# A change to a kernel

A Trainium2 kernel in Tile for eight cores. Each change is traced through the code before it is run; then its result is given, and at the end why.

## The inputs

From the reference program:

~~~python
kernel_name = 'mk_seq_postln_d1_jaxref_r4_942cfd'
~~~

The reference program's inputs, by name, type and shape, before any split over the cores:

~~~text
L0_attn_x: bfloat16 [4, 2048, 256]
L0_attn_sin: bfloat16 [1369, 16]
L0_attn_cos: bfloat16 [1369, 16]
L0_attn_w_qkv: bfloat16 [256, 768]
L0_attn_b_qkv: bfloat16 [768]
L0_attn_w_proj: bfloat16 [256, 256]
L0_attn_b_proj: bfloat16 [256]
L0_ffn_w_gate: bfloat16 [704, 256]
L0_ffn_w_up: bfloat16 [704, 256]
L0_ffn_w_down: bfloat16 [256, 704]
~~~

## The kernel

This version passes the check below.

~~~python
import concourse.bass as bass
import concourse.tile as tile
from concourse import mybir
from concourse.masks import make_identity
F32 = mybir.dt.float32
BF16 = mybir.dt.bfloat16
I32 = mybir.dt.int32
ALU = mybir.AluOpType
ACTF = mybir.ActivationFunctionType
AX = mybir.AxisListType
N_TOK, C, H, DH = 2048, 256, 16, 16
N_ROPE = 1369
PREFIX = N_TOK - N_ROPE
OWN = N_TOK // 2
INTER = 704
GROUP = [list(range(8))]
ALL = ("core_a", "core_b", "hbm")
def input_shard_spec():
    return {
        "L0_attn_x": (("core_a", "core_b"), None, None),
        "L0_ffn_w_gate": (ALL, None),
        "L0_ffn_w_up": (ALL, None),
        "L0_ffn_w_down": (ALL, None),
    }
def kernel(tc, ins, outs):
    nc = tc.nc
    x = ins["L0_attn_x"]
    cos, sin = ins["L0_attn_cos"], ins["L0_attn_sin"]
    w_qkv, b_qkv = ins["L0_attn_w_qkv"], ins["L0_attn_b_qkv"]
    w_proj, b_proj = ins["L0_attn_w_proj"], ins["L0_attn_b_proj"]
    w_gate, w_up, w_down = ins["L0_ffn_w_gate"], ins["L0_ffn_w_up"], ins["L0_ffn_w_down"]
    out = outs[0]
    V, S, G, T, SY = nc.vector, nc.scalar, nc.gpsimd, nc.tensor, nc.sync
    from contextlib import ExitStack
    with ExitStack() as es:
        pool = lambda **k: es.enter_context(tc.tile_pool(**k))
        cst = pool(name="cst", bufs=1)
        dram = pool(name="dram", bufs=1, space=bass.MemoryType.DRAM)
        wk = pool(name="wk", bufs=2)
        pP = pool(name="pP", bufs=14)
        psS = es.enter_context(tc.psum_pool(name="psS", bufs=3))
        psO = es.enter_context(tc.psum_pool(name="psO", bufs=1))
        psM = es.enter_context(tc.psum_pool(name="psM", bufs=1))
        pid = SY.partition_id()
        half = pid % 2
        vpid = V.partition_id()
        vhalf = vpid % 2
        csn = cst.tile([128, 2, 16, DH], BF16, name="csn")
        V.memset(csn[:, 0], 1.0)
        V.memset(csn[:, 1], 0.0)
        p0, j0 = PREFIX // 16, PREFIX % 16
        for i, src in ((0, cos), (1, sin)):
            S.dma_start(
                out=csn[p0 + 1 : 128, i],
                in_=src[16 - j0 : N_ROPE, :].rearrange("(p j) d -> p j d", j=16),
            )
            S.dma_start(out=csn[p0 : p0 + 1, i, j0:16, :], in_=src[0 : 16 - j0, :].unsqueeze(0))
        xn = cst.tile([128, 16, C], BF16, name="xn")
        xv = x[0, :, :].rearrange("(p j) c -> p j c", j=16)
        wqkv = cst.tile([128, 2, 3 * C], BF16, name="wqkv")
        wv_ = w_qkv[:, :].rearrange("(c p) n -> p c n", p=128)
        for q in range(4):
            hf = half if q < 2 else (1 - half)
            SY.dma_start(
                out=xn[:, q * 4 : q * 4 + 4, :],
                in_=xv[:, bass.ds(hf * 8 + (q % 2) * 4, 4), :],
            )
            if q == 0:
                S.dma_start(out=wqkv[:, :, 0 : 2 * C], in_=wv_[:, :, 0 : 2 * C])
        bqkv = cst.tile([1, 3 * C], BF16, name="bqkv")
        S.dma_start(out=bqkv[:], in_=b_qkv[:].unsqueeze(0))
        S.dma_start(out=wqkv[:, :, 2 * C : 3 * C], in_=wv_[:, :, 2 * C : 3 * C])
        bv_bc = cst.tile([128, C], BF16, name="bv_bc")
        SY.dma_start(out=bv_bc[:], in_=b_qkv[2 * C : 3 * C].partition_broadcast(128))
        bp_bc = cst.tile([128, C], BF16, name="bp_bc")
        SY.dma_start(out=bp_bc[:], in_=b_proj[:].partition_broadcast(128))
        wp = cst.tile([128, 2, C], BF16, name="wp")
        SY.dma_start(out=wp[:], in_=w_proj[:, :].rearrange("(c p) n -> p c n", p=128))
        wgu = cst.tile([88, 2, C], BF16, name="wgu")
        SY.dma_start(out=wgu[:, 0, :], in_=w_gate[:, :])
        SY.dma_start(out=wgu[:, 1, :], in_=w_up[:, :])
        wd = cst.tile([32, INTER], BF16, name="wd")
        SY.dma_start(out=wd[:], in_=w_down[:, :])
        es.enter_context(tc.manual_schedule(engines={
            mybir.EngineType.PE, mybir.EngineType.Activation, mybir.EngineType.DVE, mybir.EngineType.Pool}))
        ident = cst.tile([128, 128], BF16, name="ident")
        make_identity(nc, ident[:])
        identf = cst.tile([128, 128], F32, name="identf")
        one1 = cst.tile([1, 1], BF16, name="one1")
        G.memset(one1[:], 1.0)
        warm = cst.tile([1, 1], F32, name="warm")
        S.activation(warm[:], one1[:], ACTF.Exp)
        mhalf = cst.tile([128, 8], F32, name="mhalf")
        xT = [cst.tile([128, 2, 512], BF16, name=f"xT{i}") for i in range(4)]
        Tt = [cst.tile([128, 512], BF16, name=f"Tt{i}") for i in range(4)]
        KT = [[cst.tile([128, 512], BF16, name=f"KT{h}_{i}") for i in range(4)] for h in range(4)]
        QT = [[cst.tile([128, 512], BF16, name=f"QT{h}_{i}") for i in range(2)] for h in range(4)]
        vA = [cst.tile([128, 4, H, 32], BF16, name=f"vA{i}") for i in range(4)]
        tn = [cst.tile([128, 4, 4, 2, DH], BF16, name=f"tn{i}") for i in range(4)]
        bx = cst.tile([128, 8, C], F32, name="bx")
        bias_row = cst.tile([1, 2, H, 32], BF16, name="bias_row")
        wQK = [cst.tile([128, 2, H, 32], BF16, name=f"wqk{i}") for i in range(2)]
        bqk = cst.tile([128, 8], F32, name="bqk")
        def spread(eng, dst, src):
            eng.tensor_copy(dst[..., 0:16], src)
            eng.tensor_scalar(out=dst[..., 16:24], in0=src[..., 8:16], scalar1=-1.0, scalar2=0.0, op0=ALU.mult, op1=ALU.add)
            eng.tensor_copy(dst[..., 24:32], src[..., 0:8])
        for i in range(2):
            b_ = bqkv[:, i * C : (i + 1) * C].rearrange("p (h d) -> p h d", d=DH)
            d_ = bias_row[:, i]
            G.tensor_copy(d_[:, :, 0:16], b_)
            G.tensor_scalar(out=d_[:, :, 16:24], in0=b_[:, :, 8:16], scalar1=-1.0, scalar2=0.0, op0=ALU.mult, op1=ALU.add)
            G.tensor_copy(d_[:, :, 24:32], b_[:, :, 0:8])
        G.tensor_copy(identf[:], ident[:])
        G.memset(mhalf[:], -0.5)
        for k in range(4):
            G.memset(vA[k][:, :, :, 16:32], 0.0)
            G.memset(vA[k][:, :, :, 16:17], 1.0)
        def w_prep(i):
            for c in range(2):
                src = wqkv[:, c, i * C : (i + 1) * C].rearrange("p (h d) -> p h d", d=DH)
                d_ = wQK[i][:, c]
                V.tensor_copy(d_[:, :, 0:16], src)
                V.tensor_scalar(out=d_[:, :, 16:24], in0=src[:, :, 8:16], scalar1=-1.0, scalar2=None, op0=ALU.mult)
                V.tensor_copy(d_[:, :, 24:32], src[:, :, 0:8])
        dup = cst.tile([128, 4, 2, DH], BF16, name="dup")
        idv = ident[:].rearrange("p (g e d) -> p g e d", g=4, e=2)
        for e in range(2):
            V.tensor_tensor(out=dup[:, :, e, :], in0=idv[:, :, 0, :], in1=idv[:, :, 1, :], op=ALU.add)
        def psum(slot, shape, dt, name):
            if slot == "S":
                return psS.tile(shape, dt, name=name, tag="S")
            return psM.tile(shape, dt, name=name, tag="M")
        def tn_build(pc):
            hf = vhalf if pc < 2 else (1 - vhalf)
            for i in range(2):
                V.tensor_copy(
                    tn[pc][:, :, :, i, :],
                    csn[:, i, bass.ds(hf * 8 + (pc % 2) * 4, 4), :].unsqueeze(2).to_broadcast([128, 4, 4, DH]),
                )
        def do_T(pc, eng, slot="S"):
            ps = psum(slot, [128, 4, 128], BF16, "tps")
            for j in range(4):
                T.transpose(ps[:, j, :], tn[pc][:, j].rearrange("p g i d -> p (g i d)"), ident[:])
            f = S.copy if eng == "S" else V.tensor_copy
            f(Tt[pc][:], ps[:].rearrange("p j t -> p (j t)"))
        def do_xT(pc, eng, slot="S"):
            ps = psum(slot, [128, 2, 4, 128], BF16, "xps")
            for j in range(4):
                for c in range(2):
                    T.transpose(ps[:, c, j, :], xn[:, pc * 4 + j, c * 128 : c * 128 + 128], ident[:])
            f = S.copy if eng == "S" else V.tensor_copy
            f(xT[pc][:], ps[:].rearrange("p c j t -> p c (j t)"))
        def qk_mm(i, hg, pc, slot):
            ps = psum(slot, [128, 512], F32, "qkps")
            for c in range(2):
                T.matmul(
                    ps[:], lhsT=wQK[i][:, c, hg * 4 : hg * 4 + 4, :].rearrange("p h e -> p (h e)"),
                    rhs=xT[pc][:, c, :], start=(c == 0), stop=(c == 1),
                )
            return ps
        def do_K(hg, pc, slot="M"):
            ps = qk_mm(1, hg, pc, slot)
            V.scalar_tensor_tensor(
                out=KT[hg][pc][:], in0=ps[:], scalar=bqk[:, 4 + hg : 5 + hg], in1=Tt[pc][:], op0=ALU.add, op1=ALU.mult
            )
        def gen_Q(hg, pc, slot="M", eng="V"):
            yield ("M", 0.6)
            ps = qk_mm(0, hg, pc, slot)
            qq = wk.tile([128, 512], BF16, name="qq", tag="qq")
            V.scalar_tensor_tensor(
                out=qq[:], in0=ps[:], scalar=bqk[:, hg : hg + 1], in1=Tt[pc][:], op0=ALU.add, op1=ALU.mult
            )
            yield ("M", 0.6)
            ps2 = psum(slot, [128, 512], F32, "qdps")
            T.matmul(ps2[:], lhsT=dup[:].rearrange("p g e d -> p (g e d)"), rhs=qq[:], start=True, stop=True)
            (S.copy if eng == "S" else V.tensor_copy)(QT[hg][pc][:], ps2[:])
        def do_TX(pc):
            ps = psS.tile([128, 2, 1024], BF16, name="txps", tag="S")
            for j in range(4):
                T.transpose(ps[:, 0, j * 128 : j * 128 + 128], tn[pc][:, j].rearrange("p g i d -> p (g i d)"), ident[:])
            for j in range(4):
                for c in range(2):
                    o = (c * 4 + j) * 128
                    T.transpose(ps[:, 1, o : o + 128], xn[:, pc * 4 + j, c * 128 : c * 128 + 128], ident[:])
            V.tensor_copy(Tt[pc][:], ps[:, 0, 0:512])
            V.tensor_copy(xT[pc][:], ps[:, 1].rearrange("p (c t) -> p c t", c=2))
        def do_V4(pc):
            ps = psS.tile([128, 4, C], F32, name="vps", tag="S")
            for j in range(4):
                for c in range(2):
                    T.matmul(
                        ps[:, j], lhsT=xT[pc][:, c, j * 128 : j * 128 + 128],
                        rhs=wqkv[:, c, 2 * C : 3 * C], start=(c == 0), stop=(c == 1),
                    )
            V.tensor_tensor(
                out=vA[pc][:, :, :, 0:16], in0=ps[:].rearrange("p j (h d) -> p j h d", d=DH),
                in1=bv_bc[:].rearrange("p (h d) -> p h d", d=DH).unsqueeze(1).to_broadcast([128, 4, H, DH]), op=ALU.add,
            )
        us = lambda n: (70 + n) / 960.0
        def gen_quant(src, dst, P, nb, tg, half_scale=False):
            n = nb * 16
            yield ("D", us(n) + 0.4)
            am = wk.tile([P, nb], F32, name="am" + tg, tag="am" + tg)
            sc = wk.tile([P, nb], F32, name="sc" + tg, tag="sc" + tg)
            rc = wk.tile([P, nb], F32, name="rc" + tg, tag="rc" + tg)
            v = wk.tile([P, nb, 16], F32, name="v" + tg, tag="v" + tg)
            m = wk.tile([P, nb, 16], F32, name="m" + tg, tag="m" + tg)
            bc = lambda t: t[:].unsqueeze(2).to_broadcast([P, nb, 16])
            V.tensor_reduce(out=am[:], in_=src, axis=AX.X, op=ALU.max, apply_absolute_value=True)
            V.tensor_scalar(out=sc[:], in0=am[:], scalar1=(1.0 / 6.0) * (1 + 4e-7), scalar2=1e-12, op0=ALU.mult, op1=ALU.max)
            V.reciprocal(rc[:], sc[:])
            yield ("D", us(n) + us(n / 2))
            V.tensor_tensor(out=v[:], in0=src, in1=bc(rc), op=ALU.mult)
            V.tensor_scalar(out=m[:].bitcast(I32), in0=v[:].bitcast(I32), scalar1=0x7F800000, scalar2=None, op0=ALU.bitwise_and)
            yield ("D", us(n) + us(n / 2))
            V.tensor_scalar(out=m[:], in0=m[:], scalar1=1.0, scalar2=1.5 * 2.0**22, op0=ALU.max, op1=ALU.mult)
            V.tensor_tensor(out=v[:], in0=v[:], in1=m[:], op=ALU.add)
            yield ("D", 2 * us(n))
            V.tensor_tensor(out=v[:], in0=v[:], in1=m[:], op=ALU.subtract)
            if half_scale:
                V.tensor_scalar(out=sc[:], in0=sc[:], scalar1=0.5, scalar2=None, op0=ALU.mult)
            V.tensor_tensor(out=dst, in0=v[:], in1=bc(sc), op=ALU.mult)
        blk = lambda ap: ap.rearrange("p (b e) -> p b e", e=16)
        mine = cst.tile([128, 544], BF16, name="mine")
        every = cst.tile([128, 8, 544], BF16, name="every")
        DB = [(0, 128), (128, 256), (256, 352), (352, 480), (480, 608), (608, 704)]
        def gen_weights():
            gq = cst.tile([88, 2, C], BF16, name="gq")
            dq = cst.tile([32, INTER], BF16, name="dq")
            for i in range(2):
                yield from gen_quant(blk(wgu[:, i, :]), blk(gq[:, i, :]), 88, 16, "x", half_scale=(i == 1))
            yield from gen_quant(blk(wd[:]), blk(dq[:]), 32, 44, "h")
            yield ("M", 0.7)
            ps = psM.tile([128, 544], BF16, name="wps", tag="M")
            for i in range(2):
                for c in range(2):
                    T.transpose(ps[:, (i * 2 + c) * 88 : (i * 2 + c + 1) * 88], gq[:, i, c * 128 : c * 128 + 128], ident[0:88, 0:88])
            for c, (a, b) in enumerate(DB):
                T.transpose(ps[0 : b - a, 352 + c * 32 : 384 + c * 32], dq[:, a:b], ident[0:32, 0:32])
            V.memset(mine[96:128, :], 0.0)
            V.tensor_copy(mine[:, 0:352], ps[:, 0:352])
            for c, (a, b) in enumerate(DB):
                V.tensor_copy(mine[0 : b - a, 352 + c * 32 : 384 + c * 32], ps[0 : b - a, 352 + c * 32 : 384 + c * 32])
            with tc.collective(replica_groups=GROUP, shared_outs=[every[:]], sems=1) as cc:
                (recv,) = cc.sems
                cc.remote_dma_broadcast_einops(every[:], mine[:], remote_sem=recv, repeat="R p f -> S p R f")
                cc.wait_inc(recv, 16, acquire=[every[:]])
        CH = [(0, 256), (256, 256), (512, 256), (768, 128), (896, 128)]
        steps = []
        for ci, (q0, Q) in enumerate(CH):
            KS = 512 // Q
            for hg in range(4):
                for ktg in range(16 // KS):
                    for pr in range(2):
                        steps.append((ci, q0, Q, hg, ktg * KS, KS, pr))
        NP = len(steps) // 2
        oT = psO.tile([128, 2, 256], F32, name="oT", tag="O")
        sts, Ps, ops, onat = {}, {}, {}, {}
        def emit_S(i):
            if i >= len(steps):
                return
            ci, q0, Q, hg, kt0, KS, pr = steps[i]
            s = psS.tile([128, 2, 512], F32, name="sT", tag="S")
            qc = q0 % 512
            for k in range(KS):
                for gi in range(2):
                    r = 32 * (2 * pr + gi)
                    kt = kt0 + k
                    T.matmul(
                        s[:, gi, k * Q : (k + 1) * Q],
                        lhsT=KT[hg][kt // 4][r : r + 32, (kt % 4) * 128 : (kt % 4) * 128 + 128],
                        rhs=QT[hg][q0 // 512][r : r + 32, qc : qc + Q], start=True, stop=True,
                    )
            sts[i] = s
        def emit_E(i):
            p = pP.tile([128, 2, 512], BF16, name="pT", tag="P")
            S.activation(p[:], sts.pop(i)[:], ACTF.Exp, scale=0.25)
            Ps[i] = p
        def emit_PV(g):
            ci, q0, Q, hg, kt0, KS, _ = steps[2 * g]
            if kt0 == 0:
                ops[ci, hg] = oT[:, (ci * 4 + hg) % 2]
            o = ops[ci, hg]
            for k in range(KS):
                for pr in range(2):
                    p = Ps[2 * g + pr]
                    for gi in range(2):
                        h4 = 2 * pr + gi
                        kt = kt0 + k
                        T.matmul(
                            o[32 * h4 : 32 * h4 + 32, 0:Q], lhsT=vA[kt // 4][:, kt % 4, hg * 4 + h4, :],
                            rhs=p[:, gi, k * Q : (k + 1) * Q], start=(kt == 0), stop=(kt == 15),
                        )
            del Ps[2 * g], Ps[2 * g + 1]
            return kt0 + KS == 16
        def gen_finish_hg(ci, hg):
            q0, Q = CH[ci]
            nt = Q // 128
            o = ops.pop((ci, hg))
            if hg == 0:
                onat[ci] = wk.tile([128, nt, C], BF16, name="onat", tag="onat")
            yield ("D", us(Q))
            osb = wk.tile([128, Q], F32, name="osb", tag="osb")
            V.tensor_copy(osb[:], o[:, 0:Q])
            yield ("M", 0.5)
            ps = psM.tile([128, nt, 4, 32], F32, name="onps", tag="M")
            for t in range(nt):
                T.transpose(ps[:, t].rearrange("p g e -> p (g e)"), osb[:, t * 128 : t * 128 + 128], identf[:])
            rc = wk.tile([128, nt, 4], F32, name="rcl", tag="rcl")
            V.reciprocal(rc[:], ps[:, :, :, 16])
            V.tensor_tensor(
                out=onat[ci][:, :, hg * 64 : hg * 64 + 64].rearrange("p t (g d) -> p t g d", d=DH),
                in0=ps[:, :, :, 0:16], in1=rc[:].unsqueeze(3).to_broadcast([128, nt, 4, DH]), op=ALU.mult,
            )
        obs, left = {}, {}
        def gen_ln(src, dst, tg):
            yield ("D", us(256) + 0.3)
            st6 = wk.tile([128, 6], F32, name="st6" + tg, tag="st6" + tg)
            mv = wk.tile([128, 2], F32, name="mv" + tg, tag="mv" + tg)
            rs = wk.tile([128, 1], F32, name="rs" + tg, tag="rs" + tg)
            V.bn_stats(st6[:], src)
            V.bn_aggr(mv[:], st6[:])
            V.tensor_scalar(out=rs[:], in0=mv[:, 1:2], scalar1=1e-5, scalar2=None, op0=ALU.add)
            G.tensor_tensor(out=rs[:], in0=rs[:], in1=mhalf[:, 0:1], op=ALU.pow)
            yield ("D", us(256))
            V.tensor_scalar(out=dst, in0=src, scalar1=mv[:, 0:1], scalar2=rs[:], op0=ALU.subtract, op1=ALU.mult)
        def send_out(ci):
            q0, Q = CH[ci]
            nt, j = Q // 128, q0 // 128
            every_o = cst.tile([128, 8, nt, C], BF16, name="every_o", tag="every_o")
            with tc.collective(replica_groups=GROUP, shared_outs=[every_o[:]], sems=1) as cc:
                (recv,) = cc.sems
                cc.remote_dma_broadcast_einops(
                    every_o[:].rearrange("p r t c -> p r (t c)"), obs[ci][:].rearrange("p t c -> p (t c)"),
                    remote_sem=recv, repeat="R p f -> S p R f",
                )
                cc.wait_inc(recv, 16, acquire=[every_o[:]])
            dst = out[:, :, :].rearrange("b (p h j) c -> p b h j c", h=2, p=128)
            last = ci == len(CH) - 1
            for r in range(8):
                e = S if last and r % 2 else SY
                e.dma_start(out=dst[:, r // 2, r % 2, j : j + nt, :], in_=every_o[:, r])
        def gen_ffn(ci, t, later):
            q0, Q = CH[ci]
            nt, j = Q // 128, q0 // 128 + t
            if t == 0:
                obs[ci] = wk.tile([128, nt, C], BF16, name="ob", tag="ob")
                left[ci] = nt
            yield ("M", us(256))
            on = onat[ci]
            ps = psM.tile([128, 2, 128], BF16, name="otps", tag="M")
            for c in range(2):
                T.transpose(ps[:, c, :], on[:, t, c * 128 : c * 128 + 128], ident[:])
            oTb = wk.tile([128, 2, 128], BF16, name="oTb", tag="oTb")
            V.tensor_copy(oTb[:], ps[:])
            yield ("M", us(256))
            yp = psM.tile([128, C], F32, name="yp", tag="M")
            for c in range(2):
                T.matmul(yp[:], lhsT=oTb[:, c, :], rhs=wp[:, c, :], start=(c == 0), stop=(c == 1))
            y = wk.tile([128, C], F32, name="y", tag="y")
            V.tensor_tensor(out=y[:], in0=yp[:], in1=bx[:, j, :], op=ALU.add)
            x1 = wk.tile([128, C], F32, name="x1", tag="x1")
            yield from gen_ln(y[:], x1[:], "a")
            xq = wk.tile([128, C], BF16, name="xq", tag="xq")
            yield from gen_quant(blk(x1[:]), blk(xq[:]), 128, 16, "x")
            yield ("M", us(256))
            ps = psM.tile([128, 2, 128], BF16, name="xqps", tag="M")
            for c in range(2):
                T.transpose(ps[:, c, :], xq[:, c * 128 : c * 128 + 128], ident[:])
            xqT = wk.tile([128, 2, 128], BF16, name="xqT", tag="xqT")
            V.tensor_copy(xqT[:], ps[:])
            h = wk.tile([128, INTER], F32, name="h", tag="h")
            for s in range(2):
                yield ("G", 2 * us(352))
                gu = psS.tile([128, 2, 512], F32, name="gu", tag="S")
                for i in range(2):
                    for c in range(2):
                        o = (i * 2 + c) * 88
                        T.matmul(
                            gu[:, i, 0:352], lhsT=xqT[:, c, :], rhs=every[:, 4 * s : 4 * s + 4, o : o + 88],
                            start=(c == 0), stop=(c == 1),
                        )
                def fin(gu=gu, s=s):
                    th = wk.tile([128, 352], F32, name="th", tag="th")
                    S.activation(th[:], gu[:, 0, 0:352], ACTF.Tanh, scale=0.5)
                    V.scalar_tensor_tensor(
                        out=th[:], in0=th[:], scalar=1.0, in1=gu[:, 0, 0:352], op0=ALU.add, op1=ALU.mult
                    )
                    V.tensor_tensor(out=h[:, s * 352 : s * 352 + 352], in0=th[:], in1=gu[:, 1, 0:352], op=ALU.mult)
                later(fin)
            yield ("W", 0)
            hq = wk.tile([128, INTER], BF16, name="hq", tag="hq")
            yield from gen_quant(blk(h[:]), blk(hq[:]), 128, 44, "h")
            yield ("M", us(704))
            ps = psM.tile([128, 6, 128], BF16, name="hqps", tag="M")
            for c, (a, b) in enumerate(DB):
                T.transpose(ps[0 : b - a, c, :], hq[:, a:b], ident[:])
            hqT = wk.tile([128, 6, 128], BF16, name="hqT", tag="hqT")
            for c in (0, 3):
                V.tensor_copy(hqT[:, c : c + 2, :], ps[:, c : c + 2, :])
                V.tensor_copy(hqT[0:96, c + 2, :], ps[0:96, c + 2, :])
            yield ("M", us(256))
            y2 = psM.tile([128, C], F32, name="y2", tag="M")
            for c, (a, b) in enumerate(DB):
                T.matmul(
                    y2[:].rearrange("p (r n) -> p r n", r=8), lhsT=hqT[0 : b - a, c, :],
                    rhs=every[0 : b - a, :, 352 + c * 32 : 384 + c * 32], start=(c == 0), stop=(c == 5),
                )
            z = wk.tile([128, C], F32, name="z", tag="z")
            V.tensor_tensor(out=z[:], in0=y2[:], in1=x1[:], op=ALU.add)
            yield from gen_ln(z[:], obs[ci][:, t], "b")
            left[ci] -= 1
            if left[ci] == 0:
                send_out(ci)
        class Bg:
            def __init__(self, make):
                self.wait = 0
                self.gen = make(self)
                self.step()
            def step(self):
                self.next = next(self.gen, None)
            def run(self):
                while self.next:
                    self.step()
        tn_build(0)
        w_prep(1)
        w_prep(0)
        do_T(0, "S")
        do_xT(0, "V")
        bps = psM.tile([128, 8], F32, name="bps", tag="M")
        for i in range(2):
            for hg in range(4):
                T.matmul(
                    bps[:, i * 4 + hg : i * 4 + hg + 1],
                    lhsT=bias_row[:, i, hg * 4 : hg * 4 + 4, :].rearrange("p h e -> p (h e)"),
                    rhs=one1[:], start=True, stop=True,
                )
        V.tensor_copy(bqk[:], bps[:])
        gq0 = Bg(lambda b: gen_Q(0, 0, "S", "S"))
        gq0.step()
        do_K(0, 0, "S")
        gq0.run()
        emit_S(0)
        tn_build(1)
        do_TX(1)
        emit_S(1)
        emit_S(2)
        do_K(0, 1, "M")
        early = {0: [lambda: tn_build(2), lambda: do_TX(2), lambda: do_K(0, 2)],
                 1: [lambda: tn_build(3), lambda: do_TX(3), lambda: do_K(0, 3)],
                 2: [lambda: do_V4(0)], 4: [lambda: do_V4(1)], 6: [lambda: do_V4(2)], 8: [lambda: do_V4(3)]}
        def gen_K(hg):
            for pc in range(4):
                yield ("M", us(512))
                do_K(hg, pc)
        def gen_misc():
            yield ("D", 0)
            for j in range(8):
                G.tensor_tensor(out=bx[:, j, :], in0=xn[:, j, :], in1=bp_bc[:], op=ALU.add)
        from collections import deque
        gperiod = 0
        todo_T = deque()
        def later_for(b):
            def later(fn):
                b.wait += 1
                def f():
                    fn()
                    b.wait -= 1
                todo_T.append((gperiod + 2, f))
            return later
        bg = deque()
        for hg in range(1, 4):
            bg.append(lambda b, hg=hg: gen_Q(hg, 0))
            bg.append(lambda b, hg=hg: gen_K(hg))
        bg.append(lambda b: gen_misc())
        bg.append(lambda b: gen_weights())
        for hg in range(4):
            bg.append(lambda b, hg=hg: gen_Q(hg, 1))
        pri, act = [], []
        def on_pv(g):
            ci, q0, Q, hg, _, _, _ = steps[2 * g]
            pri.append(Bg(lambda b: gen_finish_hg(ci, hg)))
            if hg == 3:
                for t in range(Q // 128):
                    bg.append((lambda b, t=t: gen_ffn(ci, t, later_for(b)), pri[-1]))
        LAG = 4
        pv_next = 0
        credit = 0.0
        def background(g, mmax):
            nonlocal credit
            while len(act) < 2 and bg:
                e = bg[0]
                if isinstance(e, tuple):
                    if e[1].next:
                        break
                    e = e[0]
                bg.popleft()
                act.append(Bg(e))
            m_used = g_used = 0
            for b in list(pri) + list(act):
                while b.next:
                    kind, cost = b.next
                    if kind == "W":
                        if b.wait:
                            break
                        b.step()
                        continue
                    if credit <= 0:
                        break
                    if kind == "M":
                        if m_used >= mmax:
                            break
                        m_used += 1
                    elif kind == "G":
                        if g_used or g + 2 >= NP:
                            break
                        g_used += 1
                    credit -= cost
                    b.step()
            pri[:] = [b for b in pri if b.next]
            act[:] = [b for b in act if b.next]
        for g in range(NP):
            gperiod = g
            emit_E(2 * g)
            while todo_T and todo_T[0][0] <= g:
                todo_T.popleft()[1]()
            emit_E(2 * g + 1)
            emit_S(2 * g + 3)
            emit_S(2 * g + 4)
            lag = LAG if g < NP - 12 else max(1, LAG - (g - (NP - 12)) // 3)
            while pv_next <= g - lag:
                if emit_PV(pv_next):
                    on_pv(pv_next)
                pv_next += 1
            for fn in early.pop(g, []):
                fn()
            if g >= 1:
                credit = min(credit + 1.45, 2.0)
                background(g, 2 if g < 8 else 1)
        while pv_next < NP:
            if emit_PV(pv_next):
                on_pv(pv_next)
            pv_next += 1
        while todo_T:
            todo_T.popleft()[1]()
        while pri or act or bg:
            credit = 100.0
            gperiod = 0
            background(-10, 3)
            while todo_T:
                todo_T.popleft()[1]()
~~~

## The check

Each version is built for the chip and then run in the instruction-level simulator with its race detector on. The run must end, and the outputs must be finite and agree with the reference within bounds. A version can fail by a data race, a semaphore race, a deadlock, NaN or inf, wrong values, a read of memory that it has not written, or a refusal by the build. The simulator fills memory that was never written with NaN and refuses most reads of bytes that still belong to an earlier tile. Tile gives a tile its slot at its first write; tiles of one tag take their slots in the order in which the code first writes them, while other ready work may be reordered; a deadlock over slots is found when the kernel is built.

## Change 1, to the kernel above

~~~diff
--- before.py
+++ after.py
@@ -197,7 +197,7 @@
                 out=vA[pc][:, :, :, 0:16], in0=ps[:].rearrange("p j (h d) -> p j h d", d=DH),
                 in1=bv_bc[:].rearrange("p (h d) -> p h d", d=DH).unsqueeze(1).to_broadcast([128, 4, H, DH]), op=ALU.add,
             )
-        us = lambda n: (70 + n) / 960.0
+        us = lambda n: (70 + n) / 960.0 + 0.13
         def gen_quant(src, dst, P, nb, tg, half_scale=False):
             n = nb * 16
             yield ("D", us(n) + 0.4)
@@ -323,6 +323,7 @@
             V.bn_aggr(mv[:], st6[:])
             V.tensor_scalar(out=rs[:], in0=mv[:, 1:2], scalar1=1e-5, scalar2=None, op0=ALU.add)
             G.tensor_tensor(out=rs[:], in0=rs[:], in1=mhalf[:, 0:1], op=ALU.pow)
+            yield ("L", 0.9)
             yield ("D", us(256))
             V.tensor_scalar(out=dst, in0=src, scalar1=mv[:, 0:1], scalar2=rs[:], op0=ALU.subtract, op1=ALU.mult)
         def send_out(ci):
@@ -384,10 +385,12 @@
                 def fin(gu=gu, s=s):
                     th = wk.tile([128, 352], F32, name="th", tag="th")
                     S.activation(th[:], gu[:, 0, 0:352], ACTF.Tanh, scale=0.5)
-                    V.scalar_tensor_tensor(
-                        out=th[:], in0=th[:], scalar=1.0, in1=gu[:, 0, 0:352], op0=ALU.add, op1=ALU.mult
-                    )
-                    V.tensor_tensor(out=h[:, s * 352 : s * 352 + 352], in0=th[:], in1=gu[:, 1, 0:352], op=ALU.mult)
+                    def rest():
+                        V.scalar_tensor_tensor(
+                            out=th[:], in0=th[:], scalar=1.0, in1=gu[:, 0, 0:352], op0=ALU.add, op1=ALU.mult
+                        )
+                        V.tensor_tensor(out=h[:, s * 352 : s * 352 + 352], in0=th[:], in1=gu[:, 1, 0:352], op=ALU.mult)
+                    return rest
                 later(fin)
             yield ("W", 0)
             hq = wk.tile([128, INTER], BF16, name="hq", tag="hq")
@@ -416,6 +419,7 @@
         class Bg:
             def __init__(self, make):
                 self.wait = 0
+                self.ready = 0.0
                 self.gen = make(self)
                 self.step()
             def step(self):
@@ -447,9 +451,11 @@
         emit_S(1)
         emit_S(2)
         do_K(0, 1, "M")
-        early = {0: [lambda: tn_build(2), lambda: do_TX(2), lambda: do_K(0, 2)],
-                 1: [lambda: tn_build(3), lambda: do_TX(3), lambda: do_K(0, 3)],
-                 2: [lambda: do_V4(0)], 4: [lambda: do_V4(1)], 6: [lambda: do_V4(2)], 8: [lambda: do_V4(3)]}
+        early = {
+            0: [(1.8, lambda: (tn_build(2), do_TX(2)))], 1: [(0.75, lambda: do_K(0, 2))],
+            2: [(1.8, lambda: (tn_build(3), do_TX(3)))], 3: [(0.75, lambda: do_K(0, 3)), (1.2, lambda: do_V4(0))],
+            5: [(1.2, lambda: do_V4(1))], 7: [(1.2, lambda: do_V4(2))], 9: [(1.2, lambda: do_V4(3))],
+        }
         def gen_K(hg):
             for pc in range(4):
                 yield ("M", us(512))
@@ -465,8 +471,12 @@
             def later(fn):
                 b.wait += 1
                 def f():
-                    fn()
-                    b.wait -= 1
+                    rest = fn()
+                    def r():
+                        rest()
+                        b.ready = clk["dve"] + 0.15
+                        b.wait -= 1
+                    return r
                 todo_T.append((gperiod + 2, f))
             return later
         bg = deque()
@@ -486,9 +496,11 @@
                     bg.append((lambda b, t=t: gen_ffn(ci, t, later_for(b)), pri[-1]))
         LAG = 4
         pv_next = 0
-        credit = 0.0
-        def background(g, mmax):
-            nonlocal credit
+        clk = {"act": 0.0, "dve": 0.0, "m": 0.0}
+        def spend(b, cost, at):
+            clk["dve"] = max(clk["dve"], at) + cost
+            b.ready = clk["dve"] + 0.15
+        def background(g, mmax, now, end, lim):
             while len(act) < 2 and bg:
                 e = bg[0]
                 if isinstance(e, tuple):
@@ -506,26 +518,38 @@
                             break
                         b.step()
                         continue
-                    if credit <= 0:
+                    if kind == "L":
+                        b.ready += cost
+                        b.step()
+                        continue
+                    at = end if kind in "MG" else max(clk["dve"], now)
+                    if b.ready > at or max(clk["dve"], at) + cost > lim:
                         break
                     if kind == "M":
-                        if m_used >= mmax:
+                        if m_used >= mmax or clk["m"] > at:
                             break
                         m_used += 1
+                        spend(b, cost, at + 0.3)
+                        clk["m"] = b.ready
                     elif kind == "G":
                         if g_used or g + 2 >= NP:
                             break
                         g_used += 1
-                    credit -= cost
+                    else:
+                        spend(b, cost, at)
                     b.step()
             pri[:] = [b for b in pri if b.next]
             act[:] = [b for b in act if b.next]
         for g in range(NP):
             gperiod = g
+            now = clk["act"]
             emit_E(2 * g)
+            fins = []
             while todo_T and todo_T[0][0] <= g:
-                todo_T.popleft()[1]()
+                fins.append(todo_T.popleft()[1]())
+                clk["act"] += 0.344
             emit_E(2 * g + 1)
+            end = clk["act"] = clk["act"] + 1.81
             emit_S(2 * g + 3)
             emit_S(2 * g + 4)
             lag = LAG if g < NP - 12 else max(1, LAG - (g - (NP - 12)) // 3)
@@ -533,20 +557,27 @@
                 if emit_PV(pv_next):
                     on_pv(pv_next)
                 pv_next += 1
-            for fn in early.pop(g, []):
+            for cost, fn in early.pop(g, []):
                 fn()
-            if g >= 1:
-                credit = min(credit + 1.45, 2.0)
-                background(g, 2 if g < 8 else 1)
+                clk["dve"] = max(clk["dve"], end) + cost
+            background(g, 2 if g < 8 else 1, now, end, now + 1.5 if fins else end + 1.5)
+            for fn in fins:
+                clk["dve"] = max(clk["dve"], now + 1.5) + 2 * us(352)
+                fn()
         while pv_next < NP:
             if emit_PV(pv_next):
                 on_pv(pv_next)
             pv_next += 1
         while todo_T:
-            todo_T.popleft()[1]()
+            todo_T.popleft()[1]()()
         while pri or act or bg:
-            credit = 100.0
             gperiod = 0
-            background(-10, 3)
+            for b in pri + act:
+                b.ready = 0
+            clk = {"act": 0.0, "dve": 0.0, "m": 0.0}
+            background(-10, 3, 0.0, 0.0, 1e9)
+            fins = []
             while todo_T:
-                todo_T.popleft()[1]()
+                fins.append(todo_T.popleft()[1]())
+            for fn in fins:
+                fn()
~~~

### Trace

1. The diff in order, without judgement.
 - `us` gains 0.13. It is the cost unit of every generator.
 - `gen_ln` gains `yield ("L", 0.9)` between the Pool power op on `rs` and the last `tensor_scalar`.
 - `fin` is split: the Tanh into `th` stays, and the two Vector ops that read `gu` (tag "S", 3 slots) move into `rest`.
 - `Bg` gains `ready`.
 - `early` is respaced and carries costs: `do_TX(2)` at g=0, `do_K(0, 2)` at 1, `do_TX(3)` at 2, `do_K(0, 3)` and `do_V4(0)` at 3, then `do_V4` 1, 2, 3 at 5, 7, 9.
 - `f` inside `later` returns `r`, which runs `rest` and lowers `b.wait`.
 - `credit` becomes a clock model `clk` with `lim`. It decides when `background` writes `KT`, `QT`, `bx`, `every` and the FFN buffers.
 - The main loop now calls `background` at g=0 too, and runs `fins` after it. The tail loop resets the clocks.

2. Do the respaced `early` writes still precede their readers? In chunk 0, Q=256 and KS=2, so each hg has 8 ktg × 2 pr = 16 steps, and step i of hg 0 reads `KT[0][i // 4]`. Period g traces steps 2g+3 and 2g+4 before its `early` entries.
 - Step 8 is traced at g=2; `do_K(0, 2)` ran at g=1, after `do_TX(2)` at g=0.
 - Step 12 is traced at g=4; `do_K(0, 3)` ran at g=3, after `do_TX(3)` at g=2.
 Both are in time, so the hg 0 keys close.

3. Values: with lag 4, `emit_PV(p)` runs at g=p+4 and reads `vA[p // 2]`. Group 0 at g=4 has `do_V4(0)` from g=3, group 2 at g=6 has `do_V4(1)` from g=5, group 4 at g=8 has g=7, and group 6 at g=10 has g=9. This closes as well.

4. Who writes `KT[1]` and `QT[1][0]` for hg 1? Only `bg` does: its first two entries are `gen_Q(1, 0)` and `gen_K(1)`. The first reader is step 16 (hg=1, kt0=0, pr=0). `emit_S(2 * g + 4)` gives 16 at g=6, before that period's `early` and `background`. So `do_K(1, 0)` has to be traced by the end of g=5. The constructor of `Bg` advances only to the first `yield ("M", us(512))`, which stands before `do_K(hg, pc)`, so creating the generator writes nothing.

5. Costs: us(512) = 582/960 + 0.13 = 0.736. Each `gen_Q` M step costs 0.6. With no fins, `lim` is `end + 1.5`. An M step needs `b.ready <= end`, `max(clk["dve"], end) + cost <= lim`, and `clk["m"] <= end`.
 - g=0: end=1.81; `early` makes dve=1.81+1.8=3.61; lim=3.31. Q would reach 4.21 and K 4.35. Neither runs.
 - g=1: end=3.62; dve=max(3.61, 3.62)+0.75=4.37; lim=5.12. Q reaches 4.97 and runs its first half; dve=4.97, ready=m=5.12. Q's second half is not ready. K would reach 5.71 and stops.
 - g=2: end=5.43; dve=5.43+1.8=7.23; lim=6.93. Neither runs.
 - g=3: end=7.24; dve=7.24+0.75+1.2=9.19; lim=8.74. Neither runs.

6. Continuing:
 - g=4: end=9.05, no `early` entry; dve=9.19; lim=10.55. Q reaches 9.79 and passes. `spend` starts from max(9.19, 9.35), so dve=9.95 and m=10.10. `QT[1][0]` is now traced. K would reach 10.69, over 10.55, and would also meet `clk["m"] > at` (10.10 > 9.05). K stops.
 - g=5: end=10.86; `do_V4(1)` makes dve=10.86+1.2=12.06; lim=12.36. K would reach 12.80 and stops. The newly admitted `gen_Q(2, 0)` would reach 12.66 and stops.
 - g=6: `emit_S(15)`, then `emit_S(16)`, are traced while `do_K(1, 0)` has never been called.

7. Could the g=5 margin be an arithmetic slip? K is over by 0.44. Even the old `us` gives 0.606 and 12.67, still over. No wall time enters; all numbers are Python constants, and no FFN fins exist this early. The finding does not depend on a schedule.

8. Can anything else have filled `KT[1][0]`? Its only writer is the `scalar_tensor_tensor` in `do_K`, reached for hg=1 only through `gen_K(1)`. No memset covers it. Could reordering place the later write first? PE and DVE are under `manual_schedule`, and dependencies follow the order of the trace: the later write comes after the read and cannot become its producer. So `lhsT=KT[hg][kt // 4][...]` in step 16 reads a tile not yet first written. This is the failure. In the passing code the K step had credit from g=1 on, with no `lim` charged by the `early` work.

9. The delayed `rest`: does it endanger slots of tag "S"? If `gu` is made at period g, the tiles S(2g+5), S(2g+6) and then S(2g+7) follow. The last is traced at g+2, before `rest`. With fins present, `lim = now + 1.5` is below `end`, so M and G steps cannot run in front of it. A D step can: if a head group ends in that period, `V.tensor_copy(osb[:], o[:, 0:Q])` waits for the PV matmuls queued behind S(2g+7), and stands in front of `rest` on Vector. Whether that closes a cycle is left open here; it needs that coincidence and lies many periods later.

10. The other pieces. `("L", 0.9)` only raises `b.ready`; Tile still orders the Pool write of `rs` before its use. The tail assignment to `clk` is in `kernel`, whose closure cell `background`, `spend` and `r` share, so that closes. Tail fins run their Tanh ops and then their `rest` calls, keeping the data order.

11. Weighing: the unwritten `KT[1][0]` read at step 16 is certain and comes earliest in the trace. The slot cycle of step 9 is not ruled out and would come later, though a slot deadlock would be reported at build, which leaves some weight on it. The forecast is a failure by a read of memory that was never written.

Verdict before the run: it reads memory that it has not written, or goes out of bounds (chance of passing: 4 in 100).

### Result

The version read memory that it had not written, or went out of bounds.

~~~text
concourse.bass_interp.WorkerFailure: Worker process crashed during simulation: 1 (exit code 1), 2 (exit code 1), 3 (exit code 1), 4 (exit code 1), 5 (exit code 1), 6 (exit code 1), 7 (exit code 1), 8 (exit code 1)
Worker 1 raised RuntimeError: Attempt to read data for sbuf tensor KT1_0_171 (id: 32) accessed memory that's uninitialized
(The other workers' errors are in this exception's `raised`, and on stderr.)
~~~

## Trying a fix

Steps 4 to 8 of the trace found this fault: KT1_0 in the message is `KT[1][0]`, read by score step 16, traced at g=6 before any `do_K(1, 0)`. A repair must tie each reader to its writer in trace order. The same slip threatens `QT`, `bx`, `every` and `oT`, so these get deadlines too.

~~~diff
--- before.py
+++ after.py
@@ -262,4 +262,8 @@
                 return
             ci, q0, Q, hg, kt0, KS, pr = steps[i]
+            if hg or q0 >= 512:
+                need(("Q", hg, q0 // 512))
+            if hg:
+                need(("K", hg), kt0 // 4 + 2)
             s = psS.tile([128, 2, 512], F32, name="sT", tag="S")
             qc = q0 % 512
@@ -281,4 +285,6 @@
             ci, q0, Q, hg, kt0, KS, _ = steps[2 * g]
             if kt0 == 0:
+                if ci * 4 + hg >= 2:
+                    heads[ci * 4 + hg - 2].run()
                 ops[ci, hg] = oT[:, (ci * 4 + hg) % 2]
             o = ops[ci, hg]
@@ -357,4 +363,5 @@
             V.tensor_copy(oTb[:], ps[:])
             yield ("M", us(256))
+            need("bx")
             yp = psM.tile([128, C], F32, name="yp", tag="M")
             for c in range(2):
@@ -375,4 +382,5 @@
             for s in range(2):
                 yield ("G", 2 * us(352))
+                need("weights")
                 gu = psS.tile([128, 2, 512], F32, name="gu", tag="S")
                 for i in range(2):
@@ -421,8 +429,10 @@
                 self.wait = 0
                 self.ready = 0.0
+                self.n = 0
                 self.gen = make(self)
                 self.step()
             def step(self):
                 self.next = next(self.gen, None)
+                self.n += 1
             def run(self):
                 while self.next:
@@ -481,15 +491,32 @@
             return later
         bg = deque()
+        made, heads = {}, {}
+        def keyed(key, gen):
+            def make(b):
+                made[key] = b
+                return gen
+            return make
+        def need(key, upto=99):
+            while key not in made:
+                if len(act) >= 2:
+                    act.pop(0).run()
+                act.append(Bg(bg.popleft()))
+            b = made[key]
+            while b.next and b.n < upto:
+                spend(b, b.next[1], clk["act"])
+                b.step()
         for hg in range(1, 4):
-            bg.append(lambda b, hg=hg: gen_Q(hg, 0))
-            bg.append(lambda b, hg=hg: gen_K(hg))
-        bg.append(lambda b: gen_misc())
-        bg.append(lambda b: gen_weights())
+            bg.append(keyed(("Q", hg, 0), gen_Q(hg, 0)))
+            bg.append(keyed(("K", hg), gen_K(hg)))
+        bg.append(keyed("bx", gen_misc()))
+        bg.append(keyed("weights", gen_weights()))
         for hg in range(4):
-            bg.append(lambda b, hg=hg: gen_Q(hg, 1))
+            bg.append(keyed(("Q", hg, 1), gen_Q(hg, 1)))
         pri, act = [], []
         def on_pv(g):
             ci, q0, Q, hg, _, _, _ = steps[2 * g]
             pri.append(Bg(lambda b: gen_finish_hg(ci, hg)))
+            pri[-1].ready = clk["act"]
+            heads[ci * 4 + hg] = pri[-1]
             if hg == 3:
                 for t in range(Q // 128):
~~~

`need` traces the missing Q or K step before the scores that read it, and does the same for `bx` and `every`; a head's finish is traced before its half of `oT` is reused. No tile is added. The residual risk is a slot cycle over `onat` or `gu`, should the clock model let the feed-forward work fall behind; by rough count it stays ahead, so passing is more likely than not. Chance of passing: 77 in 100.

The patched version passed the check.

The run confirms that the deadlines in `need` remove the read, and the respaced clock and delayed `rest` stay. The patched version was not run on a chip. Forced steps ignore `lim`, which gives up some of the clock's pacing. No run tested the guards on `bx`, `every` and `oT`, or the later start of a head's finish, alone. The two-slot `onat` still rests on the clock; a deadline would belong there.

## Why change 1 failed

The rule is that a read of a tile needs a write traced before it; it comes from the code and the message. A write traced later cannot supply the read, whatever the engines' timing.

Before the change the credit budget protected these lines: `do_K(1, 0)` was traced at g=2, four periods ahead of its first reader.

A chip would be harmed as well (not run): by the code, PE would score against bytes that are not K.

The trace in hindsight. The forecast was right, and steps 4 to 6 decided it; the recount gives the same clock values. One remark in step 1 is false: `us` is not the cost unit of every generator, since `gen_Q` charges a literal 0.6 and `gen_misc` 0. Step 5 uses the right 0.6, so nothing later rests on it. The cycle raised in step 9 is settled for the failing version: a slot deadlock is found at build, and that version reached the simulator. The patched version keeps the delayed `rest` but makes a new head's finish wait for the period's end, so its pass shows only that it met no such cycle.

To carry over. When a budget or clock model decides how late a background producer is emitted, run it by hand up to the first consumer's fixed position in the emission order, and look for a line that forces the producer out before that consumer.
